# A change to a kernel

A Trainium2 kernel in Tile. Each change is traced through the code before it is run; then its result is given, and at the end why.

## The inputs

From the reference program:

~~~python
kernel_name = 'mk_decoder_postln_d2_seqx_r4_b2a90a'
~~~

The reference program's inputs, by name, type and shape:

~~~text
x: float32 [4, 512, 256]
ctx_1024: float32 [4, 64, 256]
mask_Bx1xSxS2_bf0: bool [4, 1, 512, 64]
L0_attn_W_qkv: float32 [256, 768]
L0_attn_b_qkv: float32 [768]
L0_attn_W_out: float32 [256, 256]
L0_attn_b_out: float32 [256]
L0_xattn_Wq: float32 [256, 256]
L0_xattn_bq: float32 [256]
L0_xattn_Wk: float32 [256, 256]
L0_xattn_bk: float32 [256]
L0_xattn_Wv: float32 [256, 256]
L0_xattn_bv: float32 [256]
L0_xattn_Wo: float32 [256, 256]
L0_xattn_bo: float32 [256]
L0_ffn_routing_W: float32 [8, 256]
L0_ffn_expert_bias: float32 [8]
L0_ffn_sW1: float32 [256, 128]
L0_ffn_sb1: float32 [128]
L0_ffn_sW2: float32 [128, 256]
L0_ffn_sb2: float32 [256]
L0_ffn_rW1: float32 [8, 256, 128]
L0_ffn_rb1: float32 [8, 128]
L0_ffn_rW2: float32 [8, 128, 256]
L0_ffn_rb2: float32 [8, 256]
L1_attn_W: float32 [768, 256]
L1_attn_b: float32 [768]
L1_xattn_q_w: float32 [256, 256]
L1_xattn_q_b: float32 [256]
L1_xattn_k_w: float32 [256, 256]
L1_xattn_k_b: float32 [256]
L1_xattn_v_w: float32 [256, 256]
L1_xattn_v_b: float32 [256]
L1_xattn_o_w: float32 [256, 256]
L1_xattn_o_b: float32 [256]
L1_ffn_w_router: float32 [256, 8]
L1_ffn_w1: float32 [8, 256, 512]
L1_ffn_w3: float32 [8, 256, 512]
L1_ffn_w2: float32 [8, 512, 256]
L1_ffn_sw1: float32 [256, 512]
L1_ffn_sw3: float32 [256, 512]
L1_ffn_sw2: float32 [512, 256]
~~~

## The kernel

This version passes the check below. Parts that the changes do not touch are left out, as marked.

~~~python
from contextlib import ExitStack
from itertools import cycle
import concourse.bass as bass
import concourse.tile as tile
from concourse import mybir
from concourse._compat import with_exitstack
from concourse.masks import make_identity
F32 = mybir.dt.float32
F32R = mybir.dt.float32r
BF16 = mybir.dt.bfloat16
U8 = mybir.dt.uint8
I32 = mybir.dt.int32
AF = mybir.ActivationFunctionType
ALU = mybir.AluOpType
AX = mybir.AxisListType
P = 128
B, S, D, H, DH = 4, 512, 256, 16, 16
SC = 64
NT = S // P
E0, H0 = 8, 128
E1, H1 = 8, 512
WIN = 64
EPS = 1e-5
NEG = -1e30
X0 = 0.45
LAG, WLEN, WN = 0.2, (1.0, 1.0, 0.6, 0.6), (26, 26, 17, 17)
ALIAS = {"x": "t"}
JT = (2 * B * S + E1 * (P - 1)) // P
STOP = None
@with_exitstack
def decoder_kernel(ctx: ExitStack, tc: tile.TileContext, a: dict, out: bass.AP):
    nc = tc.nc
    def bc(ap, axis, n):
        ap = ap.unsqueeze(axis)
        shape = list(ap.shape)
        shape[axis] = n
        return ap.to_broadcast(shape)
    cpool = ctx.enter_context(tc.tile_pool(name="const", bufs=1))
    act = ctx.enter_context(tc.tile_pool(name="acts", bufs=1))
    small = ctx.enter_context(tc.tile_pool(name="small", bufs=3))
    dram = ctx.enter_context(tc.tile_pool(name="dram", bufs=1, space=bass.MemoryType.DRAM))
    ps = {}
    def psum(name, **n_banks):
        if ps:
            ps["stack"].close()
        ps.update(n=n_banks, stack=ExitStack())
        ps["pool"] = ps["stack"].enter_context(
            tc.tile_pool(name=name, bufs=1, space=bass.MemoryType.PSUM, reuse_waits="tile")
        )
    def bank(name, dt=F32, tag="t"):
        tag = ALIAS.get(tag, tag) if "o" in ps["n"] else tag
        return ps["pool"].tile([P, 512], dt, tag=tag, name=name, bufs=ps["n"][tag])
    def banks(name, dt=F32):
        return ps["pool"].tile([P, 2, 512], dt, tag="s", name=name, bufs=ps["n"]["s"])
    ctx.callback(lambda: ps["stack"].close())
    psum("ps1", s=2, t=3, o=1)
    def load(name, pool=None, tag=None):
        t = (pool or cpool).tile(list(a[name].shape), F32, tag=tag or name, name=name + "_sb")
        nc.sync.dma_start(out=t, in_=a[name])
        return t
    def load_rows(name, pool=None, tag=None):
        t = (pool or cpool).tile(
            [P, a[name].shape[-1]], F32, tag=tag or name, name=name + "_sb"
        )
        nc.sync.dma_start(out=t, in_=a[name].partition_broadcast(P))
        return t
    def fl(ap):
        n = len(ap.shape) - 1
        if n == 1:
            return ap
        names = " ".join(f"a{i}" for i in range(n))
        return ap.rearrange(f"p {names} -> p ({names})")
    def slot(pool, tag, n, name):
        return pool.tile([P, 2, n], F32R, tag=tag, name=name)
    def staging(pool, tag, bufs):
        return lambda name: pool.tile([P, 1024], F32, tag=tag, name=name, bufs=bufs)
    def quarters(t):
        parts = cycle(t[:, i * 1024 : (i + 1) * 1024] for i in range(4))
        return lambda name: next(parts)
    def load_split(name, room, stage, off=0, eng="act"):
        shape = list(a[name].shape)
        n = 1
        for k in shape[1:]:
            n *= k
        src = a[name]
        if len(shape) > 2:
            names = " ".join(f"a{i}" for i in range(len(shape) - 1))
            src = src.rearrange(f"p {names} -> p ({names})")
        for o in range(0, n, 1024):
            m = min(1024, n - o)
            f = stage(f"{name}_f{o}")[:, :m]
            nc.sync.dma_start(out=f, in_=src[:, o : o + m])
            hi, lo = (room[:, i, off + o : off + o + m] for i in range(2))
            if eng == "act":
                nc.scalar.copy(hi, f)
            else:
                nc.vector.tensor_copy(hi, f)
            (nc.gpsimd if eng == "pool" else nc.vector).tensor_tensor(
                out=lo, in0=f, in1=hi.bitcast(F32), op=ALU.subtract
            )
        parts = [room[:, i, off : off + n] for i in range(2)]
        if len(shape) == 3:
            return tuple(v.rearrange("p (a b) -> p a b", a=shape[1]) for v in parts)
        if len(shape) == 4:
            return tuple(
                v.rearrange("p (a b c) -> p a b c", a=shape[1], b=shape[2]) for v in parts
            )
        return tuple(parts)
    def split(pool, shape, src, tag, name, bufs=2):
        hi = pool.tile(shape, F32R, tag=tag + "h", name=name + "h", bufs=bufs)
        lo = pool.tile(shape, F32R, tag=tag + "l", name=name + "l", bufs=bufs)
        nc.scalar.copy(hi, src)
        nc.vector.tensor_tensor(out=lo, in0=src, in1=hi.bitcast(F32), op=ALU.subtract)
        return hi, lo
    def mm3(o, terms, start=True, stop=True):
        n = len(terms)
        for i, ((lh, ll), (rh, rl)) in enumerate(terms):
            nc.tensor.matmul(o, lhsT=lh, rhs=rh, start=start and i == 0, stop=False)
            nc.tensor.matmul(o, lhsT=lh, rhs=rl, start=False, stop=False)
            nc.tensor.matmul(o, lhsT=ll, rhs=rh, start=False, stop=stop and i == n - 1)
    def part(hl, f):
        return f(hl[0]), f(hl[1])
    xs = [act.tile([P, NT, D], F32, tag=f"x{b}", name=f"x{b}") for b in range(B)]
    ident = cpool.tile([P, P], F32, tag="ident", name="ident")
    make_identity(nc, ident)
    ident_r = cpool.tile([P, P], F32R, tag="identr", name="identr")
    nc.vector.tensor_copy(ident_r, ident)
    ident_b = cpool.tile([P, P], BF16, tag="identb", name="identb")
    nc.vector.tensor_copy(ident_b, ident)
    tmp = xs[3][:, 0, :P]
    nc.gpsimd.memset(tmp, 0.0)
    nc.gpsimd.affine_select(
        out=tmp, in_=tmp, compare_op=ALU.is_ge, fill=NEG, base=0,
        pattern=[[-1, P]], channel_multiplier=1,
    )
    causal = cpool.tile([P, P], BF16, tag="causal", name="causal")
    nc.vector.tensor_copy(causal, tmp)
    wtmp = xs[3][:, 1, :SC]
    nc.gpsimd.memset(wtmp, 0.0)
    nc.gpsimd.affine_select(
        out=wtmp, in_=wtmp, compare_op=ALU.is_ge, fill=NEG, base=0,
        pattern=[[-1, SC]], channel_multiplier=1,
    )
    nc.gpsimd.affine_select(
        out=wtmp, in_=wtmp, compare_op=ALU.is_ge, fill=NEG, base=WIN,
        pattern=[[1, SC]], channel_multiplier=-1,
    )
    window = cpool.tile([P, 1, SC], BF16, tag="window", name="window")
    nc.vector.tensor_copy(window[:, 0], wtmp)
    zero_b = cpool.tile([P, P], BF16, tag="zerob", name="zerob")
    nc.vector.memset(zero_b, 0.0)
    own = cpool.tile([P, 8], F32, tag="own", name="own")
    nc.gpsimd.memset(own, 1.0)
    nc.gpsimd.affine_select(
        out=own, in_=own, compare_op=ALU.is_ge, fill=0.0, base=0,
        pattern=[[-DH, 8]], channel_multiplier=1,
    )
    nc.gpsimd.affine_select(
        out=own, in_=own, compare_op=ALU.is_ge, fill=0.0, base=DH - 1,
        pattern=[[DH, 8]], channel_multiplier=-1,
    )
    tri = cpool.tile([P, 8, 8], F32, tag="tri", name="tri")
    nc.gpsimd.memset(tri, 1.0)
    nc.gpsimd.affine_select(
        out=tri, in_=tri, compare_op=ALU.is_gt, fill=0.0, base=0,
        pattern=[[1, 8], [-1, 8]], channel_multiplier=0,
    )
    powc = cpool.tile([P, 2, 32], F32, tag="powc", name="powc")
    nc.gpsimd.memset(powc[:, 0], -0.5)
    nc.gpsimd.memset(powc[:, 1], 0.5)
    def transposed(b, pool, bias=None, q0=0, nq=NT, bufs=1, tag="t", name="x"):
        n = nq * P
        hi = pool.tile([P, 2, n], F32R, tag=f"{name}Th", name=f"{name}T{b}{q0}h", bufs=bufs)
        lo = pool.tile([P, 2, n], F32R, tag=f"{name}Tl", name=f"{name}T{b}{q0}l", bufs=bufs)
        per = min(2, 4 // nq)
        for c0 in range(0, 2, per):
            tp = bank(f"tp{name}{b}{q0}{c0}", tag=tag)
            cs = slice(c0, c0 + per)
            for c in range(c0, c0 + per):
                for q in range(nq):
                    o = (c - c0) * n + q * P
                    nc.tensor.transpose(
                        tp[:, o : o + P], xs[b][:, q0 + q, c * P : (c + 1) * P], ident
                    )
            tv = tp[:, : per * n].rearrange("p (c t) -> p c t", c=per)
            nc.scalar.copy(hi[:, cs], tv)
            nc.vector.tensor_tensor(
                out=lo[:, cs], in0=tv, in1=hi[:, cs].bitcast(F32), op=ALU.subtract
            )
        if bias is not None:
            x = xs[b][:, q0 : q0 + max(nq, 2)] if nq > 1 else xs[b]
            nc.gpsimd.tensor_tensor(out=x, in0=x, in1=bc(bias, 1, x.shape[1]), op=ALU.add)
        return hi, lo
    def layernorm(b, y, final=False, name="", qs=range(NT)):
        name = f"{name}{b}{qs[0]}"
        mv = small.tile([P, NT, 2], F32, tag="mv", name=f"mv{name}")
        for q in qs:
            st = small.tile([P, 6], F32, tag="st", name=f"st{name}{q}")
            nc.vector.bn_stats(out=st, in_=y[:, q])
            nc.vector.bn_aggr(out=mv[:, q, :], in_=st)
        rs = small.tile([P, NT], F32, tag="rs", name=f"rs{name}")
# ... lines 202 to 212 left out
    def residual(b, y):
        x = fl(xs[b]).rearrange("p (n k) -> p n k", n=2)
        nc.vector.tensor_tensor(out=x, in0=y, in1=x, op=ALU.add)
    def quarter(y, q):
        return y[:, q // 2, (q % 2) * D : (q % 2 + 1) * D]
    def top2(lg, n, name):
        g = w["wk"].tile([P, n, 8, 8], F32, tag="tk_g", name=f"tg{name}", bufs=1)
        e = w["wk"].tile([P, n, 8, 8], F32, tag="tk_e", name=f"te{name}", bufs=1)
        other, mine = bc(lg, 2, 8), bc(lg, 3, 8)
        nc.vector.tensor_tensor(out=g, in0=other, in1=mine, op=ALU.is_gt)
        nc.vector.tensor_tensor(out=e, in0=other, in1=mine, op=ALU.is_equal)
        nc.vector.tensor_tensor(out=e, in0=e, in1=bc(tri, 1, n), op=ALU.mult)
        nc.vector.tensor_add(g, g, e)
        m = small.tile([P, n, 8], F32, tag="tk_m", name=f"tm{name}", bufs=1)
        nc.vector.tensor_reduce(out=m, in_=g, op=ALU.add, axis=AX.X)
        nc.vector.tensor_scalar(out=m, in0=m, scalar1=2.0, scalar2=None, op0=ALU.is_lt)
        return m
    def router(b, xT, wr, name):
        p = bank(f"lg{name}{b}", tag="h")
        mm3(
            p[:8],
            [(part(wr, lambda v: v[:, kc, :]), part(xT, lambda v: v[:, kc, :])) for kc in range(2)],
        )
        t = w["wk"].tile([P, S], F32, tag="lgT", name=f"lgT{name}{b}")
        nc.scalar.copy(t[:8], p[:8])
        p = bank(f"lt{name}{b}", tag="h")
        for q in range(NT):
            nc.tensor.transpose(p[:, q * 8 : (q + 1) * 8], t[:8, q * P : (q + 1) * P], ident[:8, :8])
        return p[:, : NT * 8].rearrange("p (q e) -> p q e", q=NT)
    def run(g):
        for _ in g:
            pass
    def emit(*items):
        events = []
        for k, (t0, t1, g, n) in enumerate(items):
            for i in range(n):
                events.append((t0 + (t1 - t0) * i / n, k, i + 1 == n))
        for t, k, last in sorted(events):
            g = items[k][2]
            next(g, None)
            if last:
                run(g)
    def self_attention(pool, early, wts, prepare):
        wqkv, bqkv, wout, bout = wts
        st = []
        for n in range(2):
            t = early.tile([P, 8, 2, 64], F32R, tag=f"st{n}", name=f"st{n}", bufs=1)
            nc.gpsimd.memset(t.bitcast(F32), 0.0)
            if n:
                nc.gpsimd.memset(t[:, :, :, 32:34].bitcast(F32), 1.0)
            st.append(t)
        nms = []
        for i in range(2):
            nm = pool.tile([P, NT, 2, 64], F32R, tag=f"nm{i}", name=f"nm{i}", bufs=1)
            nc.gpsimd.memset(nm.bitcast(F32), 0.0)
            nms.append(nm)
        VW = DH + 1
        vas = []
        for i in range(2):
            va = pool.tile([P, 16, (NT - 1) * VW + 32], F32, tag=f"va{i}", name=f"va{i}", bufs=1)
            nc.gpsimd.memset(va, 0.0)
            for q in range(NT):
                nc.gpsimd.memset(va[:, :, q * VW + DH], 1.0)
            vas.append(va)
        scale = (2 * D) ** -0.5
        def project(b, pr, res):
            toks = slice(2 * pr * P, 2 * (pr + 1) * P)
            xf = early.tile([P, 2, 2 * P], F32, tag="xf", name=f"xf{b}{pr}")
            nc.sync.dma_start(out=xf, in_=a["xT"][:, b, :, toks])
            xT = split(early, [P, 2, 2 * P], xf, "x0", f"x0{b}{pr}", bufs=1)
            if pr == 0:
                nc.sync.dma_start(
# ... lines 285 to 287 left out
            vst = early.tile([P, 2, D], F32, tag="vst", name=f"vst{b}{pr}", bufs=1)
            fs = []
            pb = bank(f"pv{b}{pr}")
            for i in range(2):
                tok = slice(i * P, (i + 1) * P)
                pa = bank(f"pj{b}{pr}{i}")
                for o, w0, w1 in ((pa, 0, 512), (pb[:, i * D : (i + 1) * D], 512, 768)):
                    mm3(
                        o,
                        [
                            (
                                part(xT, lambda v: v[:, kc, tok]),
                                part(wqkv, lambda v: v[:, kc, w0:w1]),
                            )
# ... lines 302 to 304 left out
                f = early.tile([P, 2, H, DH], F32, tag="qkf", name=f"qkf{b}{pr}{i}", bufs=2)
                nc.vector.tensor_tensor(out=fl(f), in0=pa, in1=bqkv[:, :512], op=ALU.add)
                fs.append(f)
                yield
            nc.vector.tensor_tensor(
# ... lines 310 to 312 left out
            vd = dram.tile([2 * P, D], F32, tag="vd", name=f"vd{b}{pr}", bufs=2)
# ... lines 314 to 322 left out
            ts = [
                pool.tile([P, P, H], F32R, tag=f"T{n}", name=f"T{n}{b}{pr}", bufs=4)
                for n in range(2)
            ]
            for hc in range(2):
                cs = slice(8 * hc, 8 * hc + 8)
                for n in range(2):
# ... lines 330 to 348 left out
                    yield
            res["qk"].append([fl(t) for t in ts])
            if pr == 0:
                nc.gpsimd.tensor_tensor(out=xs[b], in0=xs[b], in1=bc(bout, 1, NT), op=ALU.add)
        def maxima(b, res, hl, pr):
            qT, kT = res["qk"][pr]
            h0 = hl * S
            m = small.tile([P, NT, 2], F32, tag="m", name=f"m{b}{pr}{hl}", bufs=4)
# ... lines 357 to 392 left out
        def products(b, res, hl, on):
# ... lines 394 to 396 left out
            for kbs in ((0,), (1,), (2, 3)):
# ... lines 398 to 400 left out
                for pr in range(2):
# ... lines 402 to 411 left out
                    pt = pool.tile([P, 2, S], F32, tag="p", name=f"p{b}{hl}{kbs[0]}{pr}", bufs=3)
                    nc.scalar.activation(pt[:, :, :n], sp[:, :, :n], AF.Exp, scale=scale)
                    for kb, o in zip(kbs, offs):
# ... lines 415 to 418 left out
                        )
                    pts.append(pt)
                for kb, o in zip(kbs, offs):
                    for q in range(NT):
# ... lines 423 to 432 left out
        def output(b, on):
            onv = on.rearrange("p (t c) -> p t c", c=H)
            ot = pool.tile([P, NT, H, DH], F32, tag="ot", name=f"ot{b}")
            for cg in range(4):
# ... lines 437 to 440 left out
                rz = small.tile([P, 4, NT], F32, tag="rz", name=f"rz{b}{cg}")
# ... lines 442 to 474 left out
        on = [None] * B
        def attend(b, hl):
            if hl == 0:
                on[b] = pool.tile([P, 4 * S], F32, tag="on", name=f"on{b}")
            yield from products(b, res[b], hl, on[b])
        def later(f, *args):
            yield from f(*args)
        emit(
            (0, 7, project(0, 0, res[0]), 7), (7, 14, project(0, 1, res[0]), 7),
            (7, 10, later(maxima, 0, res[0], 0, 0), 3), (14, 17, later(maxima, 0, res[0], 0, 1), 3),
        )
        items = [(0.1, 0.2, prepare(), 1)]
        for b in range(B):
            for hl in range(4):
                t = b + hl / 4
                items.append((t, t + 0.25, attend(b, hl), 3))
                if t:
                    for pr in range(2):
                        items.append(
                            (t - 0.25, t - 0.01, later(maxima, b, res[b], hl, pr), 3)
                        )
            if b:
                for pr in range(2):
                    items.append(
                        (b - 0.95 + 0.3 * pr, b - 0.6 + 0.3 * pr, project(b, pr, res[b]), 7)
                    )
                items.append((b, b + 0.25, later(lambda b: output(b, on[b]), b - 1), 6))
                if STOP != 0:
                    items.append((b + X0, b + X0 + 0.4, cross_attention(b - 1, 0), 18))
                    items.append((b + X0 + 0.4, b + X0 + 0.8, cross_attention(b - 1, 2), 18))
        emit(*items)
        return output(B - 1, on[B - 1])
    def context_keys(pool, b, c, k, name):
        kd = []
        for n in range(2):
            t = pool.tile([P, 8, SC], F32R, tag=f"kd{n}", name=f"kd{name}{n}{b}{c}")
            nc.gpsimd.tensor_tensor(
                out=t, in0=bc(k[n][:, c, b * SC : (b + 1) * SC].bitcast(F32), 1, 8),
                in1=bc(own, 2, SC), op=ALU.mult,
            )
            kd.append(fl(t))
        return kd
    def context_values(pool, ctxT, wv, bv, name):
        vds = []
        for b in range(B):
            vd = pool.tile([P, 8, 2, DH + 1], F32, tag=f"vd{b}", name=f"vd{name}{b}", bufs=1)
            nc.gpsimd.memset(vd, 0.0)
            vp = bank(f"cv{name}{b}", tag="x")
            for i in range(2):
# ... lines 524 to 538 left out
                )
            vds.append(vd)
        return vds
    def context_attention(pool, b, q0, nq, qT, vd, mask, wo, name):
# ... lines 543 to 546 left out
        sx = pool.tile([P, nq, 80], F32R, tag="sx", name=f"sx{b_}")
        nc.gpsimd.tensor_copy(sx[:, :, :SC], mask)
        oT = [
            pool.tile([P, 2, n], F32R, tag=f"xT{i}", name=f"oT{b_}{i}") for i in ("h", "l")
        ]
        for c in range(2):
            kd = context_keys(pool, b, c, w["k"], b_)
            nb = f"{b_}{c}"
            mx = small.tile([P, nq, 8], F32, tag=f"mx{nq}", name=f"mx{nb}", bufs=2)
# ... lines 556 to 575 left out
            mT = pool.tile([P, n], F32R, tag="mT", name=f"mT{nb}")
            nc.scalar.copy(mT[:80], tp[:80, :n])
            yield
            pT = pool.tile([P, 4, n], F32, tag="pT", name=f"pT{nb}")
            for j0 in range(0, 4, per):
                sp = bank(f"st{nb}{j0}", tag=tag)
                for k in range(per):
# ... lines 583 to 593 left out
                    )
                nc.scalar.activation(fl(pT[:, j0 : j0 + per]), sp, AF.Exp, scale=DH**-0.5)
                yield
            of = pool.tile([P, nq, P], F32, tag="of", name=f"of{nb}")
            op = bank(f"co{nb}", tag=tag)
            for q in range(nq):
                for j in range(4):
                    o = 34 * (4 * q + j)
                    nc.tensor.matmul(
                        op[:, o : o + 34], lhsT=pT[:, j, q * P : (q + 1) * P],
                        rhs=fl(vd[:, 4 * c + j]), start=True, stop=True,
                    )
            ov = op[:, : 4 * 34 * nq].rearrange("p (h e) -> p h e", e=DH + 1)
            z = small.tile([P, 8 * nq], F32, tag=f"z{nq}", name=f"z{nb}")
# ... lines 608 to 634 left out
    def cross_attention(b, q0, nq=2):
        pool = w["lw"]
        n = nq * P
        m8 = pool.tile([P, nq, SC], U8, tag="m8", name=f"m8{b}{q0}")
# ... lines 639 to 641 left out
        mask = pool.tile([P, nq, SC], BF16, tag="mask", name=f"mask{b}{q0}")
        nc.gpsimd.tensor_scalar_mul(mask, m8, NEG)
        xT = transposed(b, pool, w["bo0"], q0, nq, tag="x")
        yield
        qT = [pool.tile([P, 2, n], F32R, tag=f"q{i}", name=f"q{i}{b}{q0}") for i in ("h", "l")]
        p = bank(f"qp{b}{q0}", tag="x")
        for c in range(2):
            o = p[:, c * n : (c + 1) * n]
            cs = slice(c * P, (c + 1) * P)
            mm3(
                o,
                [
                    (part(w["wq0"], lambda v: v[:, kc, cs]), part(xT, lambda v: v[:, kc, :]))
                    for kc in range(2)
                ],
# ... lines 657 to 663 left out
        yield
        yield from context_attention(pool, b, q0, nq, qT, w["vd"][b], mask, w["wo0"], "a")
        layernorm(b, xs[b], name="xa", qs=range(q0, q0 + nq))
        yield
    def moe0(pool, mw, b, w):
        xT = transposed(b, pool, bufs=1, tag="h", name="e")
        yield
        lp = router(b, xT, w["wr0"], "a")
        lg = small.tile([P, NT, E0], F32, tag="lg", name=f"lg0{b}")
        nc.vector.tensor_tensor(out=lg, in0=lp, in1=bc(w["br0"], 1, NT), op=ALU.add)
        m = top2(lg, NT, f"a{b}")
        new = lambda n: small.tile([P, NT, E0], F32, tag="sp_" + n, name=f"sp{n}{b}", bufs=1)
# ... lines 676 to 696 left out
        cf = small.tile([P, NT, E0], F32, tag="cf", name=f"cf{b}", bufs=2)
# ... lines 698 to 702 left out
        cs = pool.tile([P, NT, 64], F32R, tag="cs", name=f"cs{b}", bufs=1)
# ... lines 704 to 712 left out
        cT = pool.tile([P, S], F32R, tag="cT", name=f"cT{b}", bufs=1)[:64]
# ... lines 714 to 726 left out
        def down(hT, e_):
            for q in range(NT):
                tok = slice(q * P, (q + 1) * P)
                mm3(
                    quarter(yp, q),
                    [(part(hT, lambda v: v[:, tok]), part(w["w2a"], lambda v: v[:, e_, :]))],
                    start=False, stop=e_ == E0 and q % 2 == 1,
                )
        prev = None
        for e_ in range(E0 + 1):
            hp = bank(f"h{b}{e_}", tag="h")
            mm3(
                hp,
                [
                    (part(w["w1a"], lambda v: v[:, kc, e_, :]), part(xT, lambda v: v[:, kc, :]))
                    for kc in range(2)
                ],
            )
            hf = pool.tile([P, S], F32, tag="hf", name=f"hf{b}{e_}", bufs=2)
# ... lines 746 to 750 left out
            hi = mw.tile([P, S], F32R, tag="hTh", name=f"hTh{b}{e_}", bufs=2)
            lo = mw.tile([P, S], F32R, tag="hTl", name=f"hTl{b}{e_}", bufs=2)
# ... lines 753 to 764 left out
    def query_softmax_attention(pool, wk, b, w):
        xT = transposed(b, wk, name="q", bufs=1)
        yield
        qk = []
        for n in range(2):
            hi = pool.tile([P, 2, S], F32R, tag=f"qk{n}h", name=f"qk{n}h{b}", bufs=1)
            lo = pool.tile([P, 2, S], F32R, tag=f"qk{n}l", name=f"qk{n}l{b}", bufs=1)
            for c in range(2):
# ... lines 773 to 775 left out
                mm3(
                    p,
                    [
                        (part(w["wqk1"], lambda v: v[:, kc, cs]), part(xT, lambda v: v[:, kc, :]))
                        for kc in range(2)
                    ],
# ... lines 782 to 788 left out
                yield
            qk.append((hi, lo))
        qT, kT = qk
        vh = pool.tile([P, NT, D], F32R, tag="v1h", name=f"v1h{b}", bufs=1)
        vl = pool.tile([P, NT, D], F32R, tag="v1l", name=f"v1l{b}", bufs=1)
        pr = pool.tile([P, 2, NT, S], F32R, tag="pr", name=f"pr{b}", bufs=1)
        ph, pl = pr[:, 0], pr[:, 1]
        for j in range(NT):
            tok = slice(j * P, (j + 1) * P)
            vp = bank(f"v1{b}{j}", tag="x")
            mm3(
                vp[:, :D],
                [
                    (part(xT, lambda v: v[:, kc, tok]), part(w["wv1"], lambda v: v[:, kc, :]))
                    for kc in range(2)
                ],
            )
            v = pool.tile([P, D], F32, tag="v1", name=f"v1{b}{j}", bufs=1)
# ... lines 807 to 815 left out
            mx = small.tile([P, 1], F32, tag="m1", name=f"m1{b}{j}")
            nc.vector.tensor_reduce(out=mx, in_=sp, op=ALU.max, axis=AX.X, negate=True)
            nc.vector.tensor_scalar_mul(mx, mx, 1.0 / D)
            z = small.tile([P, 1], F32, tag="z1", name=f"z1{b}{j}")
            pf = wk.tile([P, S], F32, tag="hf", name=f"pf{b}{j}", bufs=2)
# ... lines 821 to 844 left out
    def rotated(pool, p, bias, rope, which, name):
        t = pool.tile([P, 2, H, 2, 8], F32, tag="of", name=f"wx{name}")
        x, u = t[:, 0], t[:, 1]
        nc.vector.tensor_tensor(out=fl(x), in0=p, in1=bias, op=ALU.add)
        w = pool.tile([P, H, 2, 8], F32, tag="mT", name=f"ww{name}")
# ... lines 850 to 866 left out
    def window_attention(b):
        pool = w["lw"]
        xT = transposed(b, pool, w["bco"], nq=1, tag="x")
        yield
        p = bank(f"wq{b}", tag="x")
        mm3(
            p[:, :D],
            [
                (part(xT, lambda v: v[:, kc, :P]), part(w["cq"], lambda v: v[:, kc, :]))
                for kc in range(2)
            ],
        )
        tp = rotated(pool, p[:, :D], w["bcq"], w["rope"], 0, f"q{b}")
        qT = [pool.tile([P, 2, P], F32R, tag=f"q{i}", name=f"wq{i}{b}") for i in ("h", "l")]
        nc.scalar.copy(qT[0], tp)
        nc.vector.tensor_tensor(out=qT[1], in0=tp, in1=qT[0].bitcast(F32), op=ALU.subtract)
        yield
        yield from context_attention(pool, b, 0, 1, qT, w["vd"][b], window, w["co"], "b")
        layernorm(b, xs[b], name="wa")
        yield
    def gates(b, xT, w, m_all, cw_all):
        lg = small.tile([P, NT, E1], F32, tag="lg", name=f"lg1{b}")
        nc.vector.tensor_copy(lg, router(b, xT, w["wr1"], "b"))
        m = top2(lg, NT, f"b{b}")
        ts = slice(b * NT, (b + 1) * NT)
        nc.vector.tensor_copy(m_all[:, ts], m)
        mx = small.tile([P, NT], F32, tag="rmx", name=f"rmx{b}")
        nc.vector.tensor_reduce(out=mx, in_=lg, op=ALU.max, axis=AX.X)
        nc.vector.tensor_tensor(out=lg, in0=lg, in1=bc(mx, 2, E1), op=ALU.subtract)
        nc.scalar.activation(lg, lg, AF.Exp)
        cw = cw_all[:, ts]
        nc.vector.tensor_mul(cw, lg, m)
        nc.vector.tensor_reduce(out=mx, in_=cw, op=ALU.add, axis=AX.X)
        nc.vector.reciprocal(mx, mx)
        nc.vector.tensor_tensor(out=cw, in0=cw, in1=bc(mx, 2, E1), op=ALU.mult)
    def shared_expert(pool, b, xT, w):
        yp = banks(f"z{b}")
        for n in range(2):
            nc.tensor.matmul(yp[:, n], lhsT=ident_b, rhs=bc(zero_b, 1, 4), start=True, stop=False)
        def down(hT, fc):
            for q in range(NT):
                tok = slice(q * P, (q + 1) * P)
                mm3(
                    quarter(yp, q),
                    [(part(hT, lambda v: v[:, tok]), part(w["s2"], lambda v: v[:, fc, :]))],
                    start=False, stop=fc == 3 and q % 2 == 1,
                )
        prev = None
        for fc in range(4):
            fs = slice(fc * P, (fc + 1) * P)
            h1, h3 = bank(f"g1{b}{fc}", tag="h"), bank(f"g3{b}{fc}", tag="h")
            for o, n in ((h1, "s1"), (h3, "s3")):
                mm3(
                    o,
                    [
                        (part(w[n], lambda v: v[:, kc, fs]), part(xT, lambda v: v[:, kc, :]))
                        for kc in range(2)
                    ],
                )
            sg = pool.tile([P, S], F32, tag="hf", name=f"sg{b}{fc}", bufs=2)
            nc.scalar.activation(sg, h1, AF.Silu)
            nc.vector.tensor_tensor(out=sg, in0=h3, in1=sg, op=ALU.mult)
            hi = pool.tile([P, S], F32R, tag="hTh", name=f"gTh{b}{fc}", bufs=2)
            lo = pool.tile([P, S], F32R, tag="hTl", name=f"gTl{b}{fc}", bufs=2)
            nc.scalar.copy(hi, sg)
            nc.gpsimd.tensor_tensor(out=lo, in0=sg, in1=hi.bitcast(F32), op=ALU.subtract)
            yield
            if prev:
                down(*prev)
                yield
            prev = ((hi, lo), fc)
        down(*prev)
        yield
        residual(b, yp)
        nc.sync.dma_start(out=rows(acc, b), in_=xs[b])
        yield
    def dispatch(pool, wp, c, m, cw):
        n = B * NT
        keep = ("gs", "src", "dst", "eid")
        new = lambda shape, name, dt=F32: (wp if name in keep else pool).tile(
# ... lines 947 to 954 left out
        nc.tensor.matmul(pt[:, : n * E1], lhsT=c["before"], rhs=fl(mb), start=True, stop=True)
# ... lines 956 to 1020 left out
        for i in range(2):
            for half in range(2):
                ts = slice(8 * half, 8 * half + 8)
                ln = pool.tile([P, 8, P], F32R, tag="d_ln", name=f"d_ln{i}{half}", bufs=1)
                nc.vector.tensor_tensor(
                    out=ln, in0=bc(c["l128"], 1, 8), in1=bc(lf[:, i, ts], 2, P), op=ALU.is_equal
                )
                oh = pool.tile([P, 8, JT], F32, tag="d_oh", name=f"d_oh{i}{half}", bufs=1)
# ... lines 1029 to 1031 left out
                rv = pool.tile([P, 8, 4, JT], F32R, tag="d_rv", name=f"d_rv{i}{half}", bufs=1)
# ... lines 1033 to 1036 left out
                for u in range(8):
                    nc.tensor.matmul(
                        tab[:, : 4 * JT], lhsT=ln[:, u], rhs=fl(rv[:, u]),
                        start=i == 0 and half == 0 and u == 0, stop=i == 1 and half == 1 and u == 7,
                    )
# ... lines 1042 to 1059 left out
    def inc0(c, tot, new):
        t = new([B * NT, E1], "tot")
        nc.vector.tensor_copy(t, tot)
        return t
    def expert_tile(pool, j, xd, acc, src, dst, gs, eid, w):
# ... lines 1065 to 1069 left out
        xg = pool.tile([P, D], F32, tag="xg", name=f"xg{j}", bufs=3)
# ... lines 1071 to 1077 left out
        xt = pool.tile([P, 2, P], F32, tag="xt", name=f"xt{j}s", bufs=2)
# ... lines 1079 to 1086 left out
        sg = pool.tile([P, H1], F32, tag="esg", name=f"esg{j}", bufs=3)
        nc.scalar.activation(sg, hp[0], AF.Silu)
        nc.vector.tensor_tensor(out=sg, in0=hp[1], in1=sg, op=ALU.mult)
        yield
        ht = bank(f"ht{j}")
        for k in range(4):
            nc.tensor.transpose(ht[:, k * P : (k + 1) * P], sg[:, k * P : (k + 1) * P], ident)
        hT = pool.tile([P, 4, P], F32, tag="ehT", name=f"ehT{j}", bufs=2)
        nc.scalar.copy(fl(hT), ht)
        yield
        yp = bank(f"ey{j}")
        for k in range(4):
            nc.tensor.matmul(
                yp[:, :D], lhsT=hT[:, k], rhs=fl(own_w(w["e2"])[:, :, k]), start=k == 0, stop=k == 3
            )
        y = pool.tile([P, D], F32, tag="ye", name=f"ye{j}", bufs=2)
        nc.scalar.activation(y, yp[:, :D], AF.Copy, scale=gs[:, j : j + 1])
        nc.gpsimd.indirect_dma_start(
            out=acc, out_offset=bass.IndirectOffsetOnAxis(ap=dst[:, j : j + 1], axis=0),
            in_=y, in_offset=None, compute_op=ALU.add,
        )
        yield
    def dump():
        for b in range(B):
            nc.sync.dma_start(
                out=out[b * S : (b + 1) * S].rearrange("(q p) d -> p q d", p=P), in_=xs[b]
            )
    w = {}
    stacks = {}
    def open_pool(name, side):
        stacks[name] = ExitStack()
        return stacks[name].enter_context(
            tc.tile_pool(name=name, bufs=1, side=side, reuse_waits="tile")
        )
    def close(*names):
        for name in names:
            stacks.pop(name).close()
    def context_setup(wp, which):
        t = wp.tile([P, 2, 2, D], F32, tag="pT", name=f"ctx{which}")
        ctxT, wk = t[:, 0], t[:, 1]
        wv = wp.tile([P, 2, D], F32, tag="xTh", name=f"cwv{which}")
        rows = wp.tile([P, 2, D], F32, tag="qh", name=f"cb{which}")
        for v, n in ((ctxT, "ctxT"), (wk, ("wk0", "ck")[which]), (wv, ("wv0", "cv")[which])):
            nc.sync.dma_start(out=v, in_=a[n])
        bv, bk = rows[:, 0], rows[:, 1]
        nc.sync.dma_start(out=bv, in_=a[("bv0", "bcv")[which]].partition_broadcast(P))
        kh = wp.tile([P, 2, B * SC], F32R, tag="kh", name=f"kh{which}")
        kl = wp.tile([P, 2, B * SC], F32R, tag="kl", name=f"kl{which}")
        if which == 0:
            bk = load("bk0", wp)
            for c in range(2):
                kp = bank(f"kp{c}", tag="x")
                for kc in range(2):
                    nc.tensor.matmul(
                        kp[:, : B * SC], lhsT=wk[:, kc, c * P : (c + 1) * P], rhs=ctxT[:, kc, :],
                        start=kc == 0, stop=kc == 1,
                    )
                bc_ = bk[:, c : c + 1]
                nc.scalar.activation(kh[:, c, :], kp[:, : B * SC], AF.Identity, bias=bc_)
                nc.vector.scalar_tensor_tensor(
                    out=kl[:, c, :], in0=kp[:, : B * SC], scalar=bc_, in1=kh[:, c, :].bitcast(F32),
                    op0=ALU.add, op1=ALU.subtract,
                )
        else:
            nc.sync.dma_start(out=bk, in_=a["bck"].partition_broadcast(P))
            for i in range(2):
                p = bank(f"wk{i}", tag="x")
                for kc in range(2):
                    nc.tensor.matmul(
                        p[:, :D], lhsT=ctxT[:, kc, i * P : (i + 1) * P], rhs=wk[:, kc, :],
                        start=kc == 0, stop=kc == 1,
                    )
                tp = rotated(wp, p[:, :D], bk, w["rope"], 1, f"k{i}")
                ks = slice(i * P, (i + 1) * P)
                nc.scalar.copy(kh[:, :, ks], tp)
                nc.vector.tensor_tensor(
                    out=kl[:, :, ks], in0=tp, in1=kh[:, :, ks].bitcast(F32), op=ALU.subtract
                )
        w["k"] = (kh, kl)
        w["vd"] = context_values(wp, ctxT, wv, bv, "ab"[which])
    def output_biases(pool, stage, f):
        b2 = pool.tile([P, D], F32R, tag="b2", name="b2")
        one = load("first", stage)
        nc.sync.dma_start(out=f[:64, :D], in_=a["b2"])
        h = stage.tile([P, D], F32R, tag="v1", name="b2_h")
        nc.scalar.copy(h[:64], f[:64, :D])
        nc.vector.tensor_tensor(
            out=f[:64, D : 2 * D], in0=f[:64, :D], in1=h[:64].bitcast(F32), op=ALU.subtract
        )
        nc.vector.tensor_tensor(
            out=f[:64, 2 * D : 3 * D], in0=h[:64].bitcast(F32), in1=f[:64, D : 2 * D], op=ALU.subtract
        )
        nc.vector.scalar_tensor_tensor(
            out=b2[:64], in0=f[:64, 2 * D : 3 * D], scalar=one[:64], in1=f[:64, D : 2 * D],
            op0=ALU.mult, op1=ALU.add,
        )
        return b2
    lw = w["lw"] = open_pool("lw", "left")
    early = open_pool("p1b", "right")
    pool = open_pool("p1a", "right")
    wqkv = load_split("wqkv", slot(early, "wqkv", 1536, "wqkv"), staging(pool, "p", 3))
    bqkv = load_rows("bqkv", early)
    wout = load_split("wout", slot(pool, "wout", 512, "wout"), staging(pool, "p", 3))
    bout = load_rows("bout", early)
    def prepare():
        context_setup(lw, 0)
        for n in ("wq0", "wo0"):
            w[n] = load_split(n, slot(lw, n[:2], 512, n), staging(lw, "pT", 1))
        w["bq0"], w["bo0"] = load("bq0", lw), load_rows("bo0", lw, tag="bo")
        w["sel"] = lw.tile([P, 4 * P], F32R, tag="sel", name="sel")
        f = lw.tile([P, 1024], F32, tag="pT", name="sel_f")[:, : 4 * P]
        nc.sync.dma_start(out=f, in_=a["sel"])
        nc.scalar.copy(w["sel"], f)
        yield
    last = self_attention(pool, early, (wqkv, bqkv, wout, bout), prepare)
    psum("ps2", t=2, h=2, x=2, s=1)
    run(last)
    close("p1a", "p1b")
    if STOP == 0:
        close("lw")
        return dump()
    if STOP == 1:
        run(cross_attention(B - 1, 0))
        run(cross_attention(B - 1, 2))
        close("lw")
        return dump()
    mw = open_pool("mw", "right")
    wk = w["wk"] = open_pool("wk", "right")
    big = wk.tile([P, 4096], F32, tag="pr", name="stage1")
    stage = quarters(big)
    w["w1a"] = load_split("w1a", slot(mw, "w1", 2304, "w1a"), stage)
    w["w2a"] = load_split("w2a", slot(mw, "w2", 2304, "w2a"), stage)
    w["wr0"] = load_split("wr0", slot(mw, "wr", 16, "wr0"), stage)
    w["br0"] = load_rows("br0", mw)
    w["b1a"], w["b2"] = load("b1a", mw), output_biases(mw, wk, stage("b2_f"))
    w["sel2"] = wk.tile([P, 9], F32R, tag="sel2", name="sel2")
    f = stage("sel2_f")[:, :9]
    nc.sync.dma_start(out=f, in_=a["sel2"])
    nc.scalar.copy(w["sel2"], f)
    w["wqk1"] = load_split("wqk1", slot(wk, "wqk1", 1024, "wqk1"), stage)
    w["wv1"] = load_split("wv1", slot(wk, "wv1", 512, "wv1"), stage)
    w["bqk1"], w["bv1"] = load("bqk1", wk), load_rows("bv1", wk)
    def moe(b):
        yield from moe0(wk, wk, b, w)
    def query(b):
        yield from query_softmax_attention(wk, wk, b, w)
    items = [(0.0, 0.5, cross_attention(B - 1, 0), 18), (0.5, 1.0, cross_attention(B - 1, 2), 18)]
    if STOP == 2:
        emit(*items, *((b, b + 1, moe(b), 22) for b in range(B)))
        close("wk", "mw", "lw")
        return dump()
    c = {n: load(n, mw) for n in ("k16", "j", "t16", "lane1", "spare", "l128")}
    m_all = mw.tile([P, B * NT, E1], F32, tag="m_all", name="m_all")
    cw_all = mw.tile([P, B * NT, E1], F32, tag="cw_all", name="cw_all")
    xd = dram.tile([B * S, D], F32, tag="xd", name="xd")
    acc = dram.tile([B * S + P, D], F32, tag="acc", name="acc")
    rows = lambda t, b: t[b * S : (b + 1) * S].rearrange("(q p) d -> p q d", p=P)
    zero = wk.tile([P, S], F32, tag="hf", name="zero", bufs=2)[:, :D]
    nc.gpsimd.memset(zero, 0.0)
    nc.sync.dma_start(out=acc[B * S :], in_=zero)
    def prepare_rest():
        w["bco"], w["bcq"] = load_rows("bco", lw, tag="bo"), load_rows("bcq", lw)
        w["rope"] = load("rope", lw)
        context_setup(lw, 1)
        stage = staging(lw, "pT", 1)
        w["cq"] = load_split("cq", slot(lw, "wq", 512, "cq"), stage)
        w["co"] = load_split("co", slot(lw, "wo", 512, "co"), stage)
        w["wr1"] = load_split("wr1", slot(mw, "wr", 16, "wr1"), stage)
        r1, r2 = slot(mw, "w1", 2304, "s13"), slot(mw, "w2", 2304, "s2")
        for n, r, o in (("s1", r1, 0), ("s3", r1, 1024), ("s2", r2, 0)):
            w[n] = load_split(n, r, stage, off=o, eng="pool")
        yield
    def after_attention(b):
        yield from window_attention(b)
        if STOP is None:
            nc.sync.dma_start(out=rows(xd, b), in_=xs[b])
            xT = transposed(b, wk, bufs=1, tag="h", name="e")
            yield
            gates(b, xT, w, m_all, cw_all)
            yield
            if b < 2:
                yield from shared_expert(wk, b, xT, w)
    items += [(b, b + 1, moe(b), 22) for b in range(B)]
    items += [(b + 1 + LAG, b + 2 + LAG, query(b), 14) for b in range(B)]
    if STOP == 3:
        emit(*items)
        close("wk", "mw", "lw")
        return dump()
    items.append((4.0, 4.1, prepare_rest(), 1))
    times = (4.2, 5.2, 5.7, 6.2, 6.7)
    items += [(times[b], times[b] + WLEN[b], after_attention(b), WN[b]) for b in range(B)]
    emit(*items)
    close("wk", "mw") if STOP == 4 else close("wk")
    close("lw")
    if STOP == 4:
        return dump()
    psum("ps4", s=1, t=4, h=2)
    hk = open_pool("hk", "right")
    ew = open_pool("ew", "left")
    cb = {}
    bf = hk.tile([P, S], F32, tag="hf", name="before_f", bufs=2)[:, :P]
    nc.sync.dma_start(out=bf, in_=a["before"])
    c["before"] = hk.tile([P, P], BF16, tag="beforeb", name="before_b")
    nc.vector.tensor_copy(c["before"], bf)
    c["ones"] = hk.tile([P, P], BF16, tag="onesb", name="ones_b")
    nc.vector.memset(c["ones"], 1.0)
    src, dst, gs, eid = dispatch(hk, mw, c, m_all, cw_all)
    for n, shape in (("e1", [P, E1, 2, H1]), ("e3", [P, E1, 2, H1]), ("e2", [P, E1, 4, D])):
        w[n] = ew.tile(shape, F32, tag=n, name=n)
        for e in range(E1):
            nc.sync.dma_start(out=w[n][:, e], in_=a["g" + n[1]][e])
    for b in range(2, B):
        run(shared_expert(hk, b, transposed(b, hk, tag="h", name="e"), w))
    close("hk")
    psum("ps5", t=4, h=4)
    tk = open_pool("tk", "right")
    stages = [expert_tile(tk, j, xd, acc, src, dst, gs, eid, w) for j in range(JT)]
    for j in range(JT + 2):
        for d in range(3):
            if 0 <= j - d < JT:
                next(stages[j - d])
    for b in range(B):
        r = tk.tile([P, NT, D], F32, tag="rf", name=f"rf{b}", bufs=2)
        nc.sync.dma_start(out=r, in_=rows(acc, b))
        layernorm(b, r, final=True, name="fin")
    close("tk", "mw", "ew")
def _layouts(i):
    import numpy as np
    i = {k: np.asarray(v) for k, v in i.items()}
    f = np.float32
    def rows(w):
        return w.reshape(2, P, -1).transpose(1, 0, 2)
    o = {}
    x = i["x"].reshape(B * S, D)
    o["x"] = x
    o["xT"] = x.reshape(B, S, 2, P).transpose(3, 0, 2, 1)
    n = "L0_attn_"
    o["wqkv"] = i[n + "W_qkv"].reshape(2, P, H, 3, DH).transpose(1, 0, 3, 2, 4).reshape(P, 2, 3 * D)
    o["bqkv"] = i[n + "b_qkv"].reshape(H, 3, DH).transpose(1, 0, 2).reshape(1, 3 * D)
    o["wout"] = rows(i[n + "W_out"])
    o["bout"] = i[n + "b_out"][None]
    o["ctxT"] = i["ctx_1024"].reshape(B * SC, 2, P).transpose(2, 1, 0)
    o["mask"] = i["mask_Bx1xSxS2_bf0"].reshape(B, S, SC)
    n = "L0_xattn_"
    for c in "qkvo":
        o[f"w{c}0"] = rows(i[f"{n}W{c}"].T)
    for c in "qk":
        o[f"b{c}0"] = i[f"{n}b{c}"].reshape(2, P).T
    for c in "vo":
        o[f"b{c}0"] = i[f"{n}b{c}"][None]
    n = "L0_ffn_"
    o["wr0"] = rows(i[n + "routing_W"].T)
    o["br0"] = i[n + "expert_bias"][None]
    w1 = np.concatenate([i[n + "rW1"], i[n + "sW1"][None]])
    o["w1a"] = w1.reshape(E0 + 1, 2, P, H0).transpose(2, 1, 0, 3)
    o["b1a"] = np.concatenate([i[n + "rb1"], i[n + "sb1"][None]]).T
    o["w2a"] = np.concatenate([i[n + "rW2"], i[n + "sW2"][None]]).transpose(1, 0, 2)
    b2 = np.concatenate([i[n + "rb2"]] * 3 + [i[n + "sb2"][None]] * 2)
    o["b2"] = np.concatenate([b2, np.zeros((64 - len(b2), D), f)])
    first = np.ones((64, 1), f)
    first[16:24] = first[25:26] = 0
    o["first"] = first
    sel, sel2 = np.zeros((P, 4, P), f), np.zeros((P, 9), f)
    for h in range(8):
        cols = slice(h % 2 * SC, (h % 2 + 1) * SC)
        sel[:SC, h // 2, cols] = np.eye(SC)
        sel[[SC + h, SC + 8 + h], h // 2, cols] = 1
    for e in range(E0):
        sel2[[e, E0 + e], e] = 1
    sel2[24:26, E0] = 1
    o["sel"], o["sel2"] = sel.reshape(P, -1), sel2
    w, bias = i["L1_attn_W"].T, i["L1_attn_b"]
    o["wqk1"] = rows(w[:, : 2 * D])
    o["bqk1"] = bias[: 2 * D].reshape(4, P).T
    o["wv1"] = rows(w[:, 2 * D :])
    o["bv1"] = bias[None, 2 * D :]
    n = "L1_xattn_"
    for c in "qkvo":
        o["c" + c] = rows(i[f"{n}{c}_w"].T)
        o["bc" + c] = i[f"{n}{c}_b"][None]
    half = DH // 2
    freqs = (f(1.0) / f(10000.0) ** (np.arange(half, dtype=f) / f(half))).astype(f)
    ang = np.arange(P, dtype=f)[:, None] * freqs[None, :]
    cs = np.stack([np.cos(ang), np.sin(ang)], 1).astype(f)
    o["rope"] = np.stack([cs, np.concatenate([cs[:SC], cs[:SC]])], 1)
    n = "L1_ffn_"
    o["wr1"] = rows(i[n + "w_router"])
    for c in "13":
        o["g" + c] = i[f"{n}w{c}"].reshape(E1, 2, P, H1).transpose(0, 2, 1, 3)
        o["s" + c] = rows(i[f"{n}sw{c}"])
    o["g2"] = i[n + "w2"].reshape(E1, 4, P, D).transpose(0, 2, 1, 3)
    o["s2"] = i[n + "sw2"].reshape(4, P, D).transpose(1, 0, 2)
    lane = np.arange(P, dtype=f)
    row = lambda v: np.broadcast_to(np.asarray(v, f), (P, len(v)))
    o["k16"] = row(np.arange(16) * P)
    o["t16"] = row(np.arange(B * NT))
    o["j"] = row(np.arange(JT))
    o["l128"] = row(lane)
    o["lane1"] = lane[:, None] + 1
    o["spare"] = lane[:, None] + (B * S + 1)
    o["before"] = (lane[:, None] < lane[None, :]).astype(f)
    return {k: np.ascontiguousarray(v) for k, v in o.items()}
def kernel(**inputs):
    import concourse.bacc as bacc
    import numpy as np
    from concourse.bass_utils import run_bass_kernel_spmd
    nc = bacc.Bacc("TRN2", target_bir_lowering=False, num_devices=1)
    arrays, aps = {}, {}
    for name, v in _layouts(inputs).items():
        arrays[f"in_{name}"] = v
        aps[name] = nc.dram_tensor(
            f"in_{name}", v.shape, mybir.dt.from_np(v.dtype), kind="ExternalInput"
        ).ap()
    out = nc.dram_tensor("out_0", (B * S, D), F32, kind="ExternalOutput").ap()
    with tile.TileContext(nc, schedule_with_timeline_sim=True) as tc:
        decoder_kernel(tc, aps, out)
    r = run_bass_kernel_spmd(nc, [arrays], core_ids=[0])
    return np.asarray(r.results[0]["out_0"]).reshape(B, S, D)
~~~

## The check

Each version is built for the chip and then run in the instruction-level simulator with its race detector on. The run must end, and the outputs must be finite and agree with the reference within bounds. A version can fail by a data race, a semaphore race, a deadlock, NaN or inf, wrong values, a read of memory that it has not written, or a refusal by the build. The simulator fills memory that was never written with NaN and refuses most reads of bytes that still belong to an earlier tile. Tile gives a tile its slot at its first write; tiles of one tag take their slots in the order in which the code first writes them, while other ready work may be reordered; a deadlock over slots is found when the kernel is built. The race detector takes semaphore waits and drains, with what follows from them, as order. Queue order serves between TensorE's matmuls and transposes, except in the row-tile case below; on another engine it does not order a compute instruction's write after an earlier compute instruction's read, whatever the distance. It also counts as data races, when nothing orders them, two engines on one PSUM bank and 32-partition quadrant, reads included; two matmuls from different row tiles of one tiling mode into one bank and quadrant; and two Pool instructions in which different Q7 cores both read or both write the same 16 partitions, the cores being counted from each operand's start partition. A wait on an engine's compute instruction covers its earlier compute instructions. Most reads of SBUF or PSUM bytes last written under another tensor's name are refused, padding included.

## Change 1, to the kernel above

~~~diff
--- before.py
+++ after.py
@@ -23,7 +23,9 @@
 EPS = 1e-5
 NEG = -1e30
 X0 = 0.45
-LAG, WLEN, WN = 0.2, (1.0, 1.0, 0.6, 0.6), (26, 26, 17, 17)
+LAG, WLEN = 0.2, (1.0, 1.0, 1.0, 0.6)
+TP, WT = 1.05, (2.3, 3.3, 4.3, 5.3)
+SH = ((0, 4.3, 0.5), (1, 5.3, 0.6))
 ALIAS = {"x": "t"}
 JT = (2 * B * S + E1 * (P - 1)) // P
 STOP = None
@@ -1251,7 +1253,10 @@
         stage = staging(lw, "pT", 1)
         w["cq"] = load_split("cq", slot(lw, "wq", 512, "cq"), stage)
         w["co"] = load_split("co", slot(lw, "wo", 512, "co"), stage)
-        w["wr1"] = load_split("wr1", slot(mw, "wr", 16, "wr1"), stage)
+        w["wr1"] = load_split("wr1", slot(mw, "wr1", 16, "wr1"), stage)
+        yield
+    def prepare_shared():
+        stage = staging(lw, "pT", 1)
         r1, r2 = slot(mw, "w1", 2304, "s13"), slot(mw, "w2", 2304, "s2")
         for n, r, o in (("s1", r1, 0), ("s3", r1, 1024), ("s2", r2, 0)):
             w[n] = load_split(n, r, stage, off=o, eng="pool")
@@ -1260,21 +1265,22 @@
         yield from window_attention(b)
         if STOP is None:
             nc.sync.dma_start(out=rows(xd, b), in_=xs[b])
-            xT = transposed(b, wk, bufs=1, tag="h", name="e")
+            xT = w["xT", b] = transposed(b, wk, bufs=1, tag="h", name="e")
             yield
             gates(b, xT, w, m_all, cw_all)
             yield
-            if b < 2:
-                yield from shared_expert(wk, b, xT, w)
+    def shared(b):
+        yield from shared_expert(wk, b, transposed(b, wk, bufs=1, tag="h", name="e"), w)
     items += [(b, b + 1, moe(b), 22) for b in range(B)]
     items += [(b + 1 + LAG, b + 2 + LAG, query(b), 14) for b in range(B)]
     if STOP == 3:
         emit(*items)
         close("wk", "mw", "lw")
         return dump()
-    items.append((4.0, 4.1, prepare_rest(), 1))
-    times = (4.2, 5.2, 5.7, 6.2, 6.7)
-    items += [(times[b], times[b] + WLEN[b], after_attention(b), WN[b]) for b in range(B)]
+    items.append((TP, TP + 0.1, prepare_rest(), 1))
+    items.append((4.01, 4.02, prepare_shared(), 1))
+    items += [(WT[b], WT[b] + WLEN[b], after_attention(b), 17) for b in range(B)]
+    items += [(t, t + ln, shared(b), 9) for b, t, ln in SH]
     emit(*items)
     close("wk", "mw") if STOP == 4 else close("wk")
     close("lw")
~~~

### Trace

1. The diff, hunk by hunk.
 - Constants: `WN` goes. `WLEN` becomes (1.0, 1.0, 1.0, 0.6). New are `TP`, `WT` and `SH`, all emission times.
 - `prepare_rest`: `wr1` moves from tag `wr` to a new tag `wr1` in `mw`. The loads of `s1`, `s3`, `s2` (tags `w1`, `w2` of `mw`, staging tag `pT` of `lw`) move to a new generator, `prepare_shared`.
 - `after_attention`: its `transposed(b, wk, bufs=1, tag="h", name="e")` is also stored in `w["xT", b]`, and the shared expert is no longer called there. A new `shared(b)` makes its own transpose with the same tags.
 - Items: `prepare_rest` moves from 4.0 to 1.05, `prepare_shared` is at 4.01, `after_attention(b)` starts at 2.3, 3.3, 4.3, 5.3 with 17 events, and `shared` has 9 events at 4.3 and 5.3.

2. Event arithmetic. `emit` puts event i at `t0 + (t1 - t0) * i / n`, and the last event runs its generator out. The second `cross_attention(3, 2)` therefore ends at 0.5 + 0.5·17/18 = 0.972. `moe(b)` ends at b + 21/22 = b + 0.955. `query(b)` ends at b + 1.2 + 13/14 = b + 2.129.

3. Does `prepare_rest` at 1.05 replace `w["k"]`, `w["vd"]` or the `bo`, `wq`, `wo` tiles while cross attention still reads them? The last cross attention has been fully emitted by 0.972, so its reads come first and the tag slots wait for them. The dictionary entries change only afterwards. Closed.

4. Does `wr1` disturb `wr0`? `moe0` calls `router(b, xT, w["wr0"], "a")` up to moe(3). Reusing tag `wr` at 1.05 would have made the new tile wait on later routers, but the new tag gives it its own slot of 2·16·4 = 128 bytes per partition. `gates` reads `w["wr1"]`, which `load_split` writes first at 1.05. The growth is small and the whole sum cannot be formed. Closed.

5. Do `s1`, `s3`, `s2` overwrite `w1a` or `w2a` too early? `prepare_shared` is at 4.01 and moe(3) ends at 3.955, so the slots are requested after all the readers in code order. The first reader, `shared(0)`, is at 4.3. The staging tiles of tag `pT` fall within the span of `after_attention(1)` and wait for its last `pT` tile. The matmuls that release that tile need nothing from the staged weights as far as the printed lines show. Closed on those lines.

6. Is each batch ready for its window attention? query(0) ends at 2.129 against 2.3, query(1) at 3.129 against 3.3, query(2) at 4.129 against 4.3, and query(3) at 5.129 against 5.3. Closed in all four cases.

7. Where does the `e` transpose of `after_attention(0)` fall? The old counts were 26 with the shared expert and 17 without. `shared_expert` yields 1 + 2 + 2 + 2 for its four `fc` trips, then 1 and 1, which is 9, and 26 − 9 = 17 agrees. The two trailing yields follow the transpose and `gates`, so if 17 is the yield count the transpose runs at event index 15, at 2.3 + 15/17 = 3.182. Some of the yields of `context_attention` are left out, so the index is not certain. All 17 events lie between 2.3 and 3.241, however, and the last one runs whatever remains.

8. What is open at 3.182? moe(3) began at 3.0 with `xT = transposed(b, pool, bufs=1, tag="h", name="e")`, where pool is `wk`. This is the same pool and the same tags `eTh` and `eTl` with one slot each. Its readers are the matmuls `part(w["w1a"], ...), part(xT, ...)` of all nine trips of `for e_ in range(E0 + 1)`. At 3.182 moe(3) has had events 0 to 4 out of 22, so expert trips remain to be emitted.

 Other indices: Y = 12 gives 3.006, after the start of moe(3). Y = 11 gives 2.947, before the last event of moe(2) at 2.955. Lower indices fall inside moe(2). No index lands in the gap from 2.955 to 3.0.

9. Does a second live tile in a one-slot tag merely wait? The new `eTh` tile of batch 0 can be written only after the remaining w1a matmuls of moe(3) have read the old one. If those matmuls were free to run first, this would only be a delay. They must therefore be traced.

10. The matmuls write `hp = bank(f"h{b}{e_}", tag="h")`, and tag `h` has two banks under `psum("ps2", t=2, h=2, x=2, s=1)`. The transpose of batch 0 uses tag `h` too. With nq = 4, `per = min(2, 4 // nq)` is 1, so it takes two banks, tpe000 and tpe001. First writes of tag `h` follow the code: the earlier expert banks of moe(3), then tpe000, tpe001, and then the next expert bank.
 - tpe000 is filled by TensorE from `xs[0]` and freed only after `nc.scalar.copy(hi[:, cs], tv)` and the `lo` subtraction.
 - Those two write the new `eTh` and `eTl`, which have no slot until every w1a matmul of moe(3) is done.
 - tpe001 is held in the same way, so both `h` banks are occupied.
 - The next expert bank of moe(3) needs one of them before its matmul can run.

 The cycle is: next expert matmul → an `h` bank → copy into the new `eTh` → release of the old `eTh` → that same expert matmul. Moving other ready work forward cannot open it, since the order within tag `h` is fixed.

11. Did the earlier schedule contain this? There the first `after_attention` began at 4.2, after moe(3), and batch 2 transposed at about 5.7 + 0.6·15/17 = 6.23, after batch 1 ended before 6.2. The tags were never open twice across an `h` allocation. Moving the start to 2.3 removes that separation.

12. Remaining places. `after_attention(1)` transposes at about 3.3 + 15/17 = 4.18, after moe(3), and `shared(0)` runs from 4.3 to 4.74. `after_attention(2)` transposes at about 5.18, before `shared(1)` at 5.3. `after_attention(3)` transposes near 5.829, just before the last event of `shared(1)` at 5.833, which has only the residual left if the count of 17 holds. `residual` and the `acc` store read `xs[b]` after its layernorm. None of these is met before step 10.

13. Forecast. The two `h` banks and the single `eTh`/`eTl` slots form a cycle between the remaining experts of an open `moe` and the transpose of `after_attention(0)`. It does not rest on timing inside the chip, and slot deadlocks are found when the kernel is built, so the build is expected to stop with a deadlock. The residual doubt is the unseen yield counts in `context_attention` and `moe0`.

Verdict before the run: it deadlocks (chance of passing: 5 in 100).

### Result

The version deadlocked.

~~~text
DeadlockException: Deadlock detected!
Tile sxb20_7893 (needed by I-7894, InstTensorCopy from kernel.py::550) is waiting for a slot of tag 'sx' of pool 'lw' (bufs=1); all of that tag's slots are held by sxb10_7199.
Tile z0_7795 (needed by I-7796, InstMatmult from kernel.py::907) is waiting for a slot of tag 's' of pool 'ps2' (bufs=1); all of that tag's slots are held by y3_6929.
Tile eT00h_6953 (needed by I-6960, InstTensorCopy from kernel.py::188) is waiting for a slot of tag 'eTh' of pool 'wk' (bufs=1); all of that tag's slots are held by eT30h_6809.
Tile h31_6989 (needed by I-6990, InstMatmult from kernel.py::120) is waiting for a slot of tag 'h' of pool 'ps2' (bufs=2); all of that tag's slots are held by tpe000_6955, tpe001_6962.
Tile kdb20020_7897 (needed by I-7898, InstTensorTensor from kernel.py::513) is waiting for a slot of tag 'kd0' of pool 'lw' (bufs=1); all of that tag's slots are held by kdb10011_7430.
Tile kdb20120_7899 (needed by I-7900, InstTensorTensor from kernel.py::513) is waiting for a slot of tag 'kd1' of pool 'lw' (bufs=1); all of that tag's slots are held by kdb10111_7432.
Tile v121_7349 (needed by I-7350, InstTensorTensor from kernel.py::809) is waiting for a slot of tag 'v1' of pool 'wk' (bufs=1); all of that tag's slots are held by v120_7296.
Tile s122_7411 (needed by I-7412, InstMatmult from kernel.py::120) is waiting for a slot of tag 't' of pool 'ps2' (bufs=2); all of that tag's slots are held by s120_7298, s121_7351.
If the tiles on a line above must be live at the same time, raise bufs= for their tag or give some of them another tag.
  line 1407, in kernel: with tile.TileContext(nc, schedule_with_timeline_sim=True) as tc:
~~~

## Trying a fix

Step 10 found this: `eT00h_6953` waits on `eT30h_6809`, and `h31_6989` waits on `tpe000_6955` and `tpe001_6962`. A repair must route only while no `moe` or `shared` holds `eTh`. Separate one-event items do so without SBUF growth, and also cover batch 3 against `shared(1)`.

~~~diff
--- before.py
+++ after.py
@@ -27,4 +27,5 @@
 TP, WT = 1.05, (2.3, 3.3, 4.3, 5.3)
 SH = ((0, 4.3, 0.5), (1, 5.3, 0.6))
+ROUTE = (4.0, 4.26, 5.26, 5.9)
 ALIAS = {"x": "t"}
 JT = (2 * B * S + E1 * (P - 1)) // P
@@ -1266,8 +1267,7 @@
         if STOP is None:
             nc.sync.dma_start(out=rows(xd, b), in_=xs[b])
-            xT = w["xT", b] = transposed(b, wk, bufs=1, tag="h", name="e")
-            yield
-            gates(b, xT, w, m_all, cw_all)
-            yield
+    def route(b):
+        gates(b, transposed(b, wk, bufs=1, tag="h", name="e"), w, m_all, cw_all)
+        yield
     def shared(b):
         yield from shared_expert(wk, b, transposed(b, wk, bufs=1, tag="h", name="e"), w)
@@ -1282,4 +1282,6 @@
     items += [(WT[b], WT[b] + WLEN[b], after_attention(b), 17) for b in range(B)]
     items += [(t, t + ln, shared(b), 9) for b, t, ln in SH]
+    if STOP is None:
+        items += [(t, t, route(b), 1) for b, t in enumerate(ROUTE)]
     emit(*items)
     close("wk", "mw") if STOP == 4 else close("wk")
~~~

Routing falls at 4.0, 4.26, 5.26 and 5.9: after moe(3) ends at 3.955, outside both shared spans (4.3 to 4.744, 5.3 to 5.833), and after each window attention. Each batch is routed before its residual changes `xs[b]`. No tile is added. The remaining risk is a second cycle through tags `x` or `pT`, where window attention meets query and `prepare_shared`; the unseen lines leave it open, but the printed ones show none. Chance of passing: 83 in 100.

The patched version passed the check.

The run confirms that the build no longer deadlocks and the outputs agree; the patched version was not run on a chip. The patch cures the fault for the check. It gives up batch 0's routing inside `moe(3)`. "must route only" overstates: SBUF tags of its own for the routing transpose would also cut this cycle, at a cost in SBUF. The batch 3 move was not tested alone.

## Why change 1 failed

The deciding rule is the check's own: first writes within one tag follow code order. A slot wait is safe when everything that releases the older tile can run without the waiting one. Before the change, `after_attention` began at 4.2, after `moe(3)` ended at 3.955, and that gap kept the two transposes apart.

On a chip. The build stops while the instructions are being ordered, so no program exists and nothing reaches a chip.

The trace in hindsight. The forecast was right, and step 10 decided it. Recounted, the transpose runs at event index 14, and 2.3 + 14/17 = 3.1235 comes just before the `moe(3)` event at 3 + 3/22 = 3.1364, so three events were done, not five as step 8 has it; in the message `h31_6989` is numbered after `tpe001_6962`. Step 8's list of readers leaves out `router`, whose matmuls read the same `xT`; the cycle does not turn on it. The yield counts that steps 7 and 8 could not see stayed left out, but the message shows that the overlap is real. Step 5 is borne out: the patched version keeps `prepare_shared` at 4.01 and passes. The message names no tile of step 12's close pair, `after_attention(3)` and `shared(1)`, so the first run does not settle that overlap.

To carry over. When a change moves one generator's emission time so that it overlaps another, list the tags the two share, and ask whether each can hold all the slots of one tag while it waits for a slot that the other holds, as here with the one-slot `eTh` and the two `h` banks.
